# A change to a kernel

A Trainium2 kernel in raw Bass. Each change is traced through the code before it is run; then its result is given, and at the end why.

## The inputs

From the reference program:

~~~python
kernel_name = 'mk_hybrid_d4_jaxref_r8_8521d3'
~~~

The reference program's inputs, by name, type and shape:

~~~text
L0_attn_a_X: float32 [8, 512, 128]
L0_attn_a_Wq: float32 [128, 128]
L0_attn_a_Wv: float32 [128, 128]
L0_attn_a_q_norm_w: float32 [16, 8]
L0_attn_a_v_norm_w: float32 [16, 8]
L0_attn_b_Wq: float32 [128, 128]
L0_attn_b_Wk: float32 [128, 128]
L0_attn_b_Wv: float32 [128, 128]
L0_ffn_gate_w: float32 [8, 128]
L0_ffn_expert_bias: float32 [8]
L0_ffn_w_up: float32 [8, 512, 128]
L0_ffn_w_down: float32 [8, 128, 512]
L1_attn_a_Wqkv: float32 [128, 384]
L1_attn_a_bqkv: float32 [384]
L1_attn_a_Wout: float32 [128, 128]
L1_attn_a_bout: float32 [128]
L1_attn_b_Wk: float32 [128, 128]
L1_attn_b_Wq: float32 [128, 128]
L1_attn_b_Wv: float32 [128, 128]
L1_ffn_Wg: float32 [128, 8]
L1_ffn_bg: float32 [8]
L1_ffn_W1: float32 [8, 128, 512]
L1_ffn_b1: float32 [8, 512]
L1_ffn_W2: float32 [8, 512, 128]
L1_ffn_b2: float32 [8, 128]
L2_attn_a_Wq: float32 [128, 128]
L2_attn_a_bq: float32 [128]
L2_attn_a_Wk: float32 [128, 128]
L2_attn_a_bk: float32 [128]
L2_attn_a_Wv: float32 [128, 128]
L2_attn_a_bv: float32 [128]
L2_attn_a_Wo: float32 [128, 128]
L2_attn_a_bo: float32 [128]
L2_attn_b_w_qkv: float32 [128, 384]
L2_attn_b_w_proj: float32 [128, 128]
L2_attn_b_b_proj: float32 [128]
L2_attn_b_ln_gamma: float32 [128]
L2_attn_b_ln_beta: float32 [128]
L2_ffn_w_gate: float32 [352, 128]
L2_ffn_w_up: float32 [352, 128]
L2_ffn_w_down: float32 [128, 352]
L3_attn_a_qkv_w: float32 [384, 128]
L3_attn_a_qkv_b: float32 [384]
L3_attn_a_proj_w: float32 [128, 128]
L3_attn_a_proj_b: float32 [128]
L3_attn_b_w_norm_in: float32 [128]
L3_attn_b_w_norm_out: float32 [128]
L3_attn_b_router_w1: float32 [128, 64]
L3_attn_b_router_w2: float32 [64, 3]
L3_attn_b_router_b2: float32 [3]
L3_attn_b_ttt_w1: float32 [128, 32]
L3_attn_b_ttt_b1: float32 [32]
L3_attn_b_ttt_w2: float32 [32, 32]
L3_attn_b_ttt_b2: float32 [32]
L3_attn_b_lambdas: float32 [8]
L3_attn_b_slr_wq1: float32 [128, 32]
L3_attn_b_slr_wq2: float32 [128, 32]
L3_attn_b_slr_wk1: float32 [128, 32]
L3_attn_b_slr_wk2: float32 [128, 32]
L3_attn_b_slr_wv: float32 [128, 32]
L3_attn_b_slr_wo: float32 [32, 128]
L3_attn_b_slr_lam: float32 []
L3_attn_b_landmarks: float32 [64, 128]
L3_attn_b_mix_w: float32 [256, 128]
L3_attn_b_bus_compress: float32 [128, 128]
L3_attn_b_bus_expand: float32 [128, 128]
L3_attn_b_bus_publish: float32 [128, 128]
L3_ffn_w_gate: float32 [352, 128]
L3_ffn_w_up: float32 [352, 128]
L3_ffn_w_down: float32 [128, 352]
~~~

## The kernel

This version passes the check below. Parts that the changes do not touch are left out, as marked.

~~~python
import math
from contextlib import ExitStack
import numpy as np
import concourse.bass as bass
from concourse import mybir
FP32 = mybir.dt.float32
BF16 = mybir.dt.bfloat16
I32 = mybir.dt.int32
U32 = mybir.dt.uint32
ALU = mybir.AluOpType
ACT = mybir.ActivationFunctionType
AX = mybir.AxisListType
B, S, D = 8, 512, 128
# ... lines 14 to 16 left out
H, HD = 16, 8
# ... lines 18 to 32 left out
class Signal:
    def __init__(self, sem):
        self.sem, self.base, self.per = sem, PRIME, 0
    def begin(self, per):
        self.per = per
# ... lines 38 to 41 left out
    def upto(self, n):
        return self.base + n
    def end(self, rounds):
        self.base += rounds * self.per
class Chain:
    def __init__(self, signal, eng, i, passed=None):
        self.s, self.eng, self.i, self.k, self.passed = signal, eng, i, 0, passed
    def link(self, ins):
        self.k += 1
        ins.then_inc(self.s.sem, 1)
        self.eng.wait_ge(self.s.sem, self.s.at(self.i, self.k))
        if self.passed is not None:
            self.eng.sem_inc(self.passed, 1)
    def close(self):
        assert self.k <= self.s.per, (self.k, self.s.per)
        if self.s.per > self.k:
            self.eng.sem_inc(self.s.sem, self.s.per - self.k)
class Core:
    def __init__(self, nc, ctx):
        self.nc, self.ctx = nc, ctx
# ... lines 62 to 65 left out
    def begin(self, **per):
        out = []
        for name, n in per.items():
            s = self.signals[name]
            s.begin(n)
            out.append(s)
        return out
# ... lines 73 to 77 left out
        self.sem, self.count = core.ctx.enter_context(core.nc.semaphore(name)), 0
# ... lines 79 to 108 left out
def load_stage(core, dram):
    nc = core.nc
    core.pool_passed = core.ctx.enter_context(nc.semaphore("pool_passed"))
    core.w = {}
    core.X = core.sb("X", [P, NT, D])
    core.XN = core.sb("XN", [P, NT, D])
    core.XNT = core.sb("XNT", [P, NT * P])
    core.identf = core.sb("identf", [P, P])
    core.identb = core.sb("identb", [P, P], BF16)
    core.mask_qk = core.sb("mask_qk", [P, P], BF16)
    core.mask_kq = core.sb("mask_kq", [P, P], BF16)
    core.pair_q = core.sb("pair_q", [P, P], BF16)
    core.pair_k = core.sb("pair_k", [P, P], BF16)
    core.ones_rows = core.sb("ones_rows", [24, S], BF16)
    core.pick_rows = core.sb("pick_rows", [3 * 32, B, P], BF16)
    core.keep_kq = core.sb("keep_kq", [P, P])
    core.ones = core.sb("ones", [P, P])
    core.iota8 = core.sb("iota8", [P, 8])
    core.minus_half = core.sb("minus_half", [P, 8])
    core.grid_base = core.sb("grid_base", [P, 1])
    core.w_inT = core.sb("w_inT", [P, 2 * HID])
    core.w_outT = core.sb("w_outT", [P, 3, D])
    core.onesb = core.sb("onesb", [P, P], BF16)
    core.earlier = core.sb("earlier", [P, P], BF16)
    core.rank8 = core.sb("rank8", [P, 8])
    core.tri8 = core.sb("tri8", [P, 8, 8])
    core.iota_blocks = core.sb("iota_blocks", [P, ROUTED])
    core.zeros = core.sb("zeros", [P, D])
    core.rows_in = nc.dram_tensor("rows_in", [2 * ROUTED * P, D], FP32).ap()
    core.rows_out = nc.dram_tensor("rows_out", [2 * ROUTED * P, D], FP32).ap()
    core.cleared = Landed(core, "rows_cleared")
    core.clears = 4
    core.scattered = [Landed(core, f"scattered{h}") for h in range(2)]
    core.fetched = [Landed(core, f"fetched{k}") for k in range(3)]
    core.stored = [Landed(core, f"rows_stored{h}") for h in range(2)]
    core.gathered = [Landed(core, f"gathered{b}") for b in range(B)]
    core.room_up = core.sb("room_up", [P, 8, S])
    core.room_down = core.sb("room_down", [P, 8, TB, D])
    core.pieces_stored = [Landed(core, f"{n}_pieces_stored") for n in "qk"]
    core.stack_ready = [Landed(core, f"stack_ready{half}") for half in range(2)]
    core.max_placed = [Landed(core, f"max_placed{half}") for half in range(2)]
    core.ones_placed = Landed(core, "ones_placed")
    core.loads2 = core.ctx.enter_context(nc.semaphore("weights2_loaded"))
    core.work_base = None
    made = core.ctx.enter_context(nc.semaphore("constants_made"))
    done = core.ctx.enter_context(nc.semaphore("x_loaded"))
    core.loads = core.ctx.enter_context(nc.semaphore("weights_loaded"))
    core.dram, core.loads2_count = dram, 0
    dram_now = {name: src for name, src in dram.items() if name not in LATER}
    core.loads_pending = 16 * (len(dram_now) - 1)
# ... lines 159 to 161 left out
    with nc.Block() as block:
        @block.sync
        def _(sp):
            sp.dma_start(core.X[:, :, :], token_view(dram["X"])).then_inc(done, 16)
            for name, src in dram_now.items():
                if name != "X":
                    dst = core.w[name][tuple(slice(0, x) for x in src.shape)]
                    sp.dma_start(dst, src).then_inc(core.loads, 16)
            sp.wait_ge(done, 16)
        @block.vector
        def _(dve):
            for s in core.signals.values():
                dve.sem_inc(s.sem, PRIME)
        @block.gpsimd
        def _(pool):
# ... lines 177 to 212 left out
            pool.memset(core.grid_base[:, :], GRID_BASE).then_inc(made, 1)
# ... lines 214 to 228 left out
def store_stage(core, out):
    nc = core.nc
    stored = core.ctx.enter_context(nc.semaphore("stored"))
    with nc.Block() as block:
        @block.sync
        def _(sp):
            sp.dma_start(token_view(out), core.X[:, :, :]).then_inc(stored, 16)
            sp.wait_ge(stored, 16)
def norm_stage(core, name, turned=True):
    nc = core.nc
    with ExitStack() as ctx:
# ... lines 240 to 242 left out
        rstd = ctx.enter_context(nc.sbuf_tensor(f"{name}_rstd", [P, 2, TB], FP32))
        ps = ctx.enter_context(nc.psum_tensor(f"{name}_ps", [P, 4, S], FP32))
        sig = core.begin(dve_step=1, stats_ready=1, rstd_ready=1, norm_ready=1, pool_norm_ready=1, normT_in_psum=1,
                         normT_ready=1)
        dve_step, stats_ready, rstd_ready, norm_ready, pool_norm_ready, normT_in_psum, normT_ready = sig
        block = ctx.enter_context(nc.Block())
# ... lines 249 to 251 left out
            def _(sp):
                sp.wait_ge(core.loads, pending)
# ... lines 254 to 260 left out
        def _(dve):
            ch = Chain(dve_step, dve, 0)
            for b in range(B + 1):
                u = b % 2
                if b < B:
                    for t in range(TB):
                        st = dve.bn_stats(stats[:, u, t, :], core.X[:, b * TB + t, :])
                    ch.link(st)
                    if b >= 2:
                        dve.wait_ge(pool_norm_ready.sem, pool_norm_ready.upto(b - 1))
                    for t in range(TB):
                        ag = dve.bn_aggr(mv[:, u, t, :], stats[:, u, t, :])
                    ch.link(ag)
                    dve.tensor_scalar(var[:, u, :], mv[:, u, :, 1], LN_EPS, None, ALU.add).then_inc(stats_ready.sem, 1)
                if b > 0:
                    normalise(dve, b - 1, (0, 1)).then_inc(norm_ready.sem, 1)
            dve_step.per = ch.k
        @block.gpsimd
        def _(pool):
            for b in range(B):
                u = b % 2
                pool.wait_ge(stats_ready.sem, stats_ready.upto(b + 1))
                if b >= 2:
                    pool.wait_ge(norm_ready.sem, norm_ready.upto(b - 1))
                pool.tensor_tensor(rstd[:, u, :], var[:, u, :], core.minus_half[:, 0:TB], ALU.pow).then_inc(rstd_ready.sem, 1)
                normalise(pool, b, (2, 3)).then_inc(pool_norm_ready.sem, 1)
        if turned:
            @block.tensor
            def _(pe):
                for b in range(B):
                    if b >= 4:
                        pe.wait_ge(normT_ready.sem, normT_ready.upto(b - 3))
                    pe.wait_ge(norm_ready.sem, norm_ready.upto(b + 1))
                    for t in range(TB):
                        if t == 2:
                            pe.wait_ge(pool_norm_ready.sem, pool_norm_ready.upto(b + 1))
                        tr = pe.transpose(ps[:, b % 4, t * P:(t + 1) * P], core.XN[:, b * TB + t, :], core.identf[:, :])
                    tr.then_inc(normT_in_psum.sem, 1)
            @block.scalar
            def _(act):
                for b in range(B):
                    act.wait_ge(normT_in_psum.sem, normT_in_psum.upto(b + 1))
                    act.activation(core.XNT[:, b * S:(b + 1) * S], ps[:, b % 4, :], ACT.Copy).then_inc(normT_ready.sem, 1)
    for s in sig[1:5]:
        s.per = B
    for s in sig[5:]:
        s.per = B * turned
    core.end(1, sig)
class RowNorm:
    def __init__(self, core, sb, banks, passes=1):
        self.core, self.banks, self.passes = core, banks, passes
# ... lines 312 to 316 left out
        self.sig = core.begin(row_stats_ready=B, row_rstd_ready=B, row_bias_ready=B, row_norm_ready=B, rowT_in_psum=B, rowT_ready=B)
# ... lines 318 to 336 left out
    def normalise(self, act, b):
        act.wait_ge(self.bias_ready.sem, self.bias_ready.upto(b + 1))
        for n in range(b % B * TB, (b % B + 1) * TB):
            e = act.activation(self.core.XN[:, n, :], self.core.X[:, n, :], ACT.Identity, bias=self.shift[:, n:n + 1],
                               scale=self.rstd[:, n:n + 1])
        e.then_inc(self.norm_ready.sem, 1)
    def normalise_tile(self, act, b, t):
# ... lines 344 to 346 left out
        e = act.activation(self.core.XN[:, n, :], self.core.X[:, n, :], ACT.Identity, bias=self.shift[:, n:n + 1],
                           scale=self.rstd[:, n:n + 1])
# ... lines 349 to 371 left out
def heads_attention_stage(core, name, w, wo=None, bo=None, qk_bias=None, v_bias=None, rope=None, eps=0.0,
                          out_norm=None, grouped=False, carry=False):
    nc = core.nc
    scale = 1.0 if grouped else 1.0 / math.sqrt(HD)
# ... lines 376 to 384 left out
    ALL = B * STEPS
# ... lines 386 to 391 left out
    with ExitStack() as ctx:
# ... lines 393 to 433 left out
        sig = core.begin(spare_ready=1, spare_read=1, first_piece=1, q_pieces_ready=1, k_pieces_ready=1, scores_ready=1, scores_read=1,
# ... lines 435 to 442 left out
        if grouped:
            flat_stored = own.enter_context(nc.semaphore(f"{name}_flat_stored"))
            regrouped = [own.enter_context(nc.semaphore(f"{name}_{n}_regrouped")) for n in "qk"]
        block = ctx.enter_context(nc.Block())
# ... lines 447 to 516 left out
        def _(sp):
            def store_pieces(n, a):
                sp.wait_ge(pieces_ready[a].sem, pieces_ready[a].upto(n + 1))
                if n >= 1:
                    for half in range(2):
                        sp.wait_ge(stack_ready[half].sem, stack_ready[half].after(4 * n))
# ... lines 523 to 526 left out
            def place_stack(n, half):
                for a in range(2):
                    sp.wait_ge(pieces_stored[a].sem, pieces_stored[a].after(PLACES * (n + 1)))
                if n >= 2:
                    sp.wait_ge(scoresT_ready.sem, scoresT_ready.upto((n - 2) * STEPS + (2 * half + 2) * L))
                for a, dst in enumerate((qs[n % 2], ks[n % 2])):
                    for hh in range(2):
                        sp.dma_start(dst[64 * hh:64 * hh + STACK, 4 * half:4 * half + 4, :],
                                     stack[a, :, 2 * hh + half].rearrange("k d c s -> k d (c s)")).then_inc(stack_ready[half].sem, 16)
            def place_max(n):
                b, half = n // 2, n % 2
                sp.wait_ge(spare_read.sem, spare_read.upto(use["max", n] + 1))
                for hh in range(2):
                    sp.dma_start(qs[b % 2][64 * hh + M_ROW:64 * hh + M_ROW + 3, 4 * half:4 * half + 4, :],
                                 mT[12 * hh:12 * hh + 12, :]).then_inc(max_placed[half].sem, 16)
# ... lines 542 to 678 left out
        def _(act):
            def exponentials(T, b, g, l):
# ... lines 681 to 685 left out
                act.activation(probs(n % 3, c, 0)[:, 2 * p:2 * p + 2, :], ps_t[:, :, 0:width[c]],
                               ACT.Exp, scale=scale).then_inc(probs_ready.sem, 1)
# ... lines 688 to 817 left out
        def _(dve):
# ... lines 819 to 828 left out
            def split_maxima(n):
                b, half = n // 2, n % 2
                dve.wait_ge(scores_read.sem, scores_read.upto(b * STEPS + (2 * half + 2) * L))
# ... lines 832 to 851 left out
            def subtract_first(what, n):
# ... lines 853 to 856 left out
                dve.tensor_tensor(turn[a][1][:, :], ps_x[:, :], piece[a][0][:, :], ALU.subtract).then_inc(spare_read.sem, 1)
# ... lines 858 to 957 left out
    spare_ready.per = spare_read.per = len(use)
    scores_ready.per = scores_read.per = scoresT_ready.per = probs_ready.per = ALL
    probs_kept.per = ALL * causal
    max_ready.per = 2 * B
    q_pieces_ready.per = k_pieces_ready.per = B
    first_piece.per = 2 * B * (rope is None and not grouped)
    pv_ready.per, pv_read.per = B * QUADS * NC, B * QUADS
    bias_added.per = B * out_normed
    stats_ready.per = rstd_ready.per = B * out_normed
    out_ready.per = B * (out_normed or grouped)
    out_read.per = B
    v_ready.per = B * grouped
# ... lines 970 to 976 left out
def batch_norm_stage(core, name):
    nc = core.nc
    with ExitStack() as ctx:
# ... lines 980 to 992 left out
        sig = core.begin(dve_step=1, stats_ready=1, out_ready=1, sum_ready=1, rstd_ready=1, row_bias_ready=1, norm_ready=B)
        dve_step, stats_ready, out_ready, sum_ready, rstd_ready, shift_ready, norm_ready = sig
        made = ctx.enter_context(nc.semaphore(f"{name}_made"))
        block = ctx.enter_context(nc.Block())
# ... lines 997 to 999 left out
        def _(dve):
            ch = Chain(dve_step, dve, 0)
            dve.memset(average[:, :], 1.0 / P).then_inc(made, 1)
            for b in range(B):
                for t in range(TB):
                    e = dve.bn_stats(stats[:, b, t, :], core.XN[:, b * TB + t, :])
            ch.link(e)
            for b in range(B):
                e = dve.bn_aggr(mv[:, b, :], stats[:, b, :, :].rearrange("p t s -> p (t s)"))
            ch.link(e)
            dve.tensor_copy(both[:, 0, :], mv[:, :, 0])
            ch.link(dve.tensor_tensor(sq[:, :], mv[:, :, 0], mv[:, :, 0], ALU.mult))
            dve.tensor_tensor(both[:, 1, :], sq[:, :], mv[:, :, 1], ALU.add).then_inc(stats_ready.sem, 1)
            dve.wait_ge(out_ready.sem, out_ready.upto(1))
            ch.link(dve.tensor_copy(mean[:, :, :], ps[:, :, :]))
            ch.link(dve.tensor_tensor(msq[:, :], mean[:, 0, :], mean[:, 0, :], ALU.mult))
            ch.link(dve.tensor_tensor(var[:, :], mean[:, 1, :], msq[:, :], ALU.subtract))
            dve.tensor_scalar(var[:, :], var[:, :], LN_EPS, None, ALU.add).then_inc(sum_ready.sem, 1)
            dve.wait_ge(rstd_ready.sem, rstd_ready.upto(1))
            dve.scalar_tensor_tensor(shift[:, :], mean[:, 0, :], -1.0, rstd[:, :], ALU.mult, ALU.mult).then_inc(shift_ready.sem, 1)
            for b in range(B):
                dve.wait_ge(norm_ready.sem, norm_ready.upto(b + 1))
                e = dve.tensor_tensor(batch(core.X, b), batch(core.X, b), batch(core.XN, b), ALU.add)
            ch.link(e)
            dve_step.per = ch.k
        @block.gpsimd
        def _(pool):
            pool.wait_ge(sum_ready.sem, sum_ready.upto(1))
            pool.tensor_tensor(rstd[:, :], var[:, :], core.minus_half[:, 0:1].broadcast_to([P, B]), ALU.pow).then_inc(rstd_ready.sem, 1)
        @block.tensor
        def _(pe):
            pe.wait_ge(made, 1)
            pe.wait_ge(stats_ready.sem, stats_ready.upto(1))
            pe.matmul(ps[:, :, :].rearrange("p a b -> p (a b)"), average[:, :], both[:, :, :].rearrange("p a b -> p (a b)"),
                      start=True, stop=True).then_inc(out_ready.sem, 1)
        @block.scalar
        def _(act):
            act.wait_ge(shift_ready.sem, shift_ready.upto(1))
            for b in range(B):
                act.activation(batch(core.XN, b), batch(core.XN, b), ACT.Identity, bias=shift[:, b:b + 1],
                               scale=rstd[:, b:b + 1]).then_inc(norm_ready.sem, 1)
    core.end(1, sig)
def single_head_attention_stage(core, name, w):
    nc = core.nc
    scale = 1.0 / math.sqrt(D)
    with ExitStack() as ctx:
# ... lines 1046 to 1062 left out
        sig = core.begin(dve_step=1, qT_in_psum=B + 1, qT_ready=B + 1, tokens_in_psum=B, v_ready=B, scores_ready=B * TB,
# ... lines 1064 to 1066 left out
        block = ctx.enter_context(nc.Block())
# ... lines 1068 to 1129 left out
        def _(act):
# ... lines 1131 to 1140 left out
            act.activation(wqk[:, :], ps_q[:, 0:D], ACT.Copy, scale=scale).then_inc(qT_ready.sem, 1)
# ... lines 1142 to 1159 left out
        def _(pool):
            for i in range(-2, B + 2):
                if 0 <= i + 2 < B:
                    rows.roots(pool, i + 2)
                if 0 <= i - 2 < B:
                    b = i - 2
                    pool.wait_ge(out_read.sem, out_read.upto(b + 1))
                    x = core.X[:, b * TB:(b + 1) * TB, :]
                    pool.tensor_tensor(x, x, y[b % 2][:, :, :], ALU.add).then_inc(out_added.sem, 1)
# ... lines 1169 to 1204 left out
def linear_attention_stage(core, name, w, masks, v_scale):
    nc = core.nc
    ROWS, WAVES = 4, 4
    ALL = B * WAVES
    with ExitStack() as ctx:
# ... lines 1210 to 1230 left out
        sig = core.begin(dve_step=1, v_zeroed=1, tokens_in_psum=1, squares_ready=1, sums_ready=1, roots_ready=1, v_ready=1,
# ... lines 1232 to 1236 left out
        block = ctx.enter_context(nc.Block())
# ... lines 1238 to 1324 left out
        def _(sp):
            for rows in (core.rows_in, core.rows_out):
                for k in range(core.clears // 2):
                    n = 2 * ROUTED * P // (core.clears // 2)
                    sp.dma_start(rows[k * n:(k + 1) * n, :].rearrange("(k p) d -> p k d", p=P),
                                 core.zeros[:, :].rearrange("p (a d) -> p a d", a=1).broadcast_to([P, n // P, D])).then_inc(core.cleared.sem, 16)
        @block.scalar
        def _(act):
            def squares(b):
# ... lines 1334 to 1336 left out
                act.activation(sq[:, :, :], ps_p[:, :, :], ACT.Square).then_inc(squares_ready.sem, 1)
# ... lines 1338 to 1348 left out
            def read_output(b):
                act.wait_ge(pv_ready.sem, pv_ready.upto((b + 1) * WAVES))
                act.activation(oT[:, :], ps_o[:, :], ACT.Copy, scale=v_scale).then_inc(oT_ready.sem, 1)
# ... lines 1352 to 1462 left out
    v_zeroed.per = 2
    kT_ready.per = scores_ready.per = scores_copied.per = upper_kept.per = lower_kept.per = pv_ready.per = ALL
    for s in (tokens_in_psum, squares_ready, sums_ready, roots_ready, v_ready, qT_in_psum, qT_ready, state_in_psum, state_ready,
              oT_ready, back_in_psum, out_ready, out_added):
        s.per = B
    core.end(1, sig)
def batch_attention_stage(core, name, w, bias, wo, bo):
    nc = core.nc
    scale = HD ** -0.5
    TURNS, HALF = TB, B // 2
# ... lines 1473 to 1475 left out
    with ExitStack() as ctx:
# ... lines 1477 to 1506 left out
        sig = core.begin(dve_step=1, pool_step=1, stats_ready=TURNS, rstd_ready=TURNS, shifted_ready=TURNS, norm_ready=TURNS,
# ... lines 1508 to 1514 left out
        block = ctx.enter_context(nc.Block())
# ... lines 1516 to 1539 left out
        def _(pe):
            def token_transposes(i):
                pe.wait_ge(norm_ready.sem, norm_ready.upto(i + 1))
                for n in range(2):
                    if i >= 1:
                        pe.wait_ge(xT_ready.sem, xT_ready.upto(2 * (i - 1) + n + 1))
# ... lines 1546 to 1550 left out
            def projections(i):
                if i == 0:
                    pe.wait_ge(weight_ready.sem, weight_ready.upto(2))
                for b in range(B):
                    if b % HALF == 0:
                        pe.wait_ge(xT_ready.sem, xT_ready.upto(2 * i + b // HALF + 1))
# ... lines 1557 to 1578 left out
            def att_transposes(i):
                pe.wait_ge(attn_ready.sem, attn_ready.upto(i + 1))
                for n in range(2):
                    pe.wait_ge(xT_ready.sem, xT_ready.upto(2 * min(i + 2, TURNS - 1) + n + 1))
# ... lines 1583 to 1608 left out
        def _(act):
            def normalise(i):
                act.wait_ge(shift_ready.sem, shift_ready.upto(i + 1))
                for b in range(B):
                    a = act.activation(core.XN[:, tile(b, i), :], core.X[:, tile(b, i), :], ACT.Identity,
                                       bias=shift[:, i, b:b + 1], scale=rstd[:, i, b:b + 1])
                a.then_inc(norm_ready.sem, 1)
            def read_tokens(i):
                if i >= 2:
                    act.wait_ge(proj_in_psum.sem, proj_in_psum.upto(B * (i - 1)))
                for n in range(2):
                    act.wait_ge(xT_in_psum.sem, xT_in_psum.upto(2 * i + n + 1))
                    act.activation(xT[i % 2][:, HALF * n:HALF * (n + 1), :], ps_t[n][:, :, :], ACT.Copy).then_inc(xT_ready.sem, 1)
# ... lines 1622 to 1627 left out
            def exponentials(i):
                act.wait_ge(scores_ready.sem, scores_ready.upto(i + 1))
                x = e[i % 2][:, :, :, :]
                act.activation(x, x, ACT.Exp, scale=scale).then_inc(probs_ready.sem, 1)
# ... lines 1632 to 1691 left out
        def _(dve):
# ... lines 1693 to 1709 left out
            def scores(i):
# ... lines 1711 to 1720 left out
                dve.tensor_tensor(e[i % 2][:, :, :, :], sc[:, :, :, :],
                                  top[:, :, :].rearrange("p b (h a) -> p b h a", a=1).broadcast_to([P, B, H, B]),
                                  ALU.subtract).then_inc(scores_ready.sem, 1)
# ... lines 1724 to 1776 left out
def mixer_stage(core, name, w, meanT):
    nc = core.nc
    DH, SLOTS, NR = 32, 64, 3
    RMS_EPS = 1.1920929e-07
    scale, land_scale = 1.0 / math.sqrt(DH), 1.0 / math.sqrt(D)
    ALL = NT
    with ExitStack() as ctx:
# ... lines 1784 to 1830 left out
        sig = core.begin(dve_step=1, pool_step=1, stats_ready=1, rstd_ready=1, norm_ready=1, pool_norm_ready=1, normT_in_psum=1,
# ... lines 1832 to 1841 left out
        started = ctx.enter_context(nc.semaphore(f"{name}_started"))
        block = ctx.enter_context(nc.Block())
# ... lines 1844 to 1959 left out
        def _(act):
# ... lines 1961 to 1984 left out
            def read_context(b):
# ... lines 1986 to 1990 left out
                act.activation(ctxT[:, :], ps_x[:, :], ACT.Copy, scale=weight[:, b:b + 1]).then_inc(context_ready.sem, 1)
# ... lines 1992 to 1999 left out
            def route_hidden():
                act.wait_ge(route_in_psum.sem, route_in_psum.upto(1))
                act.activation(hidden[:, :], ps_x[0:SLOTS, 0:B], ACT.Silu, scale=1.0 / S).then_inc(silu_ready.sem, 1)
# ... lines 2003 to 2043 left out
        def _(pool):
# ... lines 2045 to 2091 left out
            pool_step.per = ch.k
        @block.vector
        def _(dve):
            ch = Chain(dve_step, dve, 0)
# ... lines 2096 to 2108 left out
            def rescale(b):
# ... lines 2110 to 2113 left out
                for t in range(TB):
                    e = dve.tensor_scalar(xr[u][:, t, :], core.X[:, b * TB + t, :], mv[:, u, t, 0:1], rstd[:, u, 1, t:t + 1],
                                          ALU.subtract, ALU.mult)
# ... lines 2117 to 2191 left out
            dve_step.per = ch.k
# ... lines 2193 to 2195 left out
        s.per = B
    for s in (scores_ready, max_ready, probs_ready, ratio_ready, diag_ready, attn_ready, attnT_in_psum, attnT_ready):
        s.per = ALL
    route_in_psum.per = 4
    core.end(1, sig)
def bus_stage(core, name, w, meanT):
    nc = core.nc
    with ExitStack() as ctx:
# ... lines 2204 to 2211 left out
        in_psum = ctx.enter_context(nc.semaphore(f"{name}_in_psum"))
        copied = ctx.enter_context(nc.semaphore(f"{name}_copied"))
        block = ctx.enter_context(nc.Block())
        @block.tensor
        def _(pe):
            pe.matmul(ps_c[:, :], w["l3b_bus"][:, 0:D], meanT[:, :], start=True, stop=True).then_inc(in_psum, 1)
            pe.wait_ge(copied, 1)
            pe.matmul(ps_p[:, :], w["l3b_bus"][:, D:2 * D], summary[:, :], start=True, stop=True).then_inc(in_psum, 1)
            pe.wait_ge(copied, 2)
            for b in range(B):
                mm = pe.matmul(ps_y[:, b, :], published[:, b, :], w["l3b_bus"][:, 2 * D:3 * D], start=True, stop=True)
            mm.then_inc(in_psum, 1)
        @block.vector
        def _(dve):
            dve.wait_ge(in_psum, 1)
            dve.tensor_copy(summary[:, :], ps_c[:, :]).then_inc(copied, 1)
            dve.wait_ge(in_psum, 2)
            dve.tensor_copy(published[:, :, :], ps_p[:, :].rearrange("p (b a) -> p b a", a=1).broadcast_to([P, B, P])).then_inc(copied, 1)
            dve.wait_ge(in_psum, 3)
            dve.tensor_scalar(y[:, :, :], ps_y[:, :, :], 0.1, None, ALU.mult).then_inc(copied, 1)
            dve.wait_ge(copied, 3)
            x = core.X[:, :, :].rearrange("p (b t) d -> p b t d", b=B)
            dve.tensor_tensor(x, x, y[:, :, :].rearrange("p b (a d) -> p b a d", a=1).broadcast_to([P, B, TB, D]),
                              ALU.add).then_inc(copied, 1)
def routed_experts_stage(core, name, w, bias, up, down, top2=False, b1=None, b2=None):
    nc = core.nc
    NE, NC = 8, 4
    K = 2 if top2 else 1
    HALVES, HT = 2, NT // 2
    HB = HT * K + NE
    GROUP = 4
    HG = HB // GROUP
    ALL, RING = HALVES * HG, 3
    TILES = B // HALVES
    with ExitStack() as ctx:
# ... lines 2247 to 2262 left out
        blocks = sb("blocks", [P, HALVES, NE])
        upto = sb("upto", [P, HALVES, NE, NE])
# ... lines 2265 to 2295 left out
        sig = core.begin(dve_step=1, proj_in_psum=1, shifted_ready=1, exp_ready=1, chosen_ready=1, counts_in_psum=1, slots_ready=1,
                         owners_ready=1, b1_ready=1, xT_in_psum=1, xT_ready=1, up_ready=1, act_ready=1, down_ready=1, down_read=1,
                         stats_ready=1, roots_ready=1, own_up_ready=1)
        (dve_step, proj_in_psum, shifted_ready, exp_ready, chosen_ready, counts_in_psum, slots_ready, owners_ready, b1_ready,
         xT_in_psum, xT_ready, up_ready, act_ready, down_ready, down_read, stats_ready, roots_ready, own_up_ready) = sig
        cleared, scattered, fetched, stored, gathered = core.cleared, core.scattered, core.fetched, core.stored, core.gathered
        rows_in, rows_out = core.rows_in, core.rows_out
        block = ctx.enter_context(nc.Block())
# ... lines 2304 to 2315 left out
        def _(sp):
            def fetch(G):
                if G % HG == 0:
                    sp.wait_ge(scattered[G // HG].sem, scattered[G // HG].after(HT * K))
                if G >= RING:
                    sp.wait_ge(xT_in_psum.sem, xT_in_psum.upto(G - RING + 1))
                sp.dma_start(x_in[G % RING][:, :, :], group_rows(rows_in, G)).then_inc(fetched[G % RING].sem, 16)
            def store(G):
                sp.wait_ge(down_read.sem, down_read.upto(G + 1))
                sp.dma_start(group_rows(rows_out, G), y[G % 2][:, :, :]).then_inc(stored[G % 2].sem, 16)
            for G in range(RING - 1):
                fetch(G)
            for G in range(ALL):
                if G + RING - 1 < ALL:
                    fetch(G + RING - 1)
                store(G)
        @block.gpsimd
        def _(pool):
            for b in range(B):
                rows.roots(pool, b)
            pool.wait_ge(cleared.sem, 16 * core.clears)
            def scatter(h):
                for t in range(h * HT, (h + 1) * HT):
                    for k in range(K):
                        if h > 0:
                            pool.wait_ge(up_ready.sem, up_ready.upto((h - 1) * HB + (t - h * HT) * K + k + 1))
                        pool.indirect_dma_start(rows_in[:, :], bass.IndirectOffsetOnAxis(slot_u[k][:, t:t + 1], 0),
                                                core.XN[:, t, :], None).then_inc(scattered[h].sem, 16)
            def gather(h):
                for k in range(2):
                    pool.wait_ge(stored[k].sem, stored[k].after(HG * (h + 1) // 2))
                for t in range(h * HT, (h + 1) * HT):
                    for k in range(K):
                        if h + 1 < HALVES:
                            pool.wait_ge(up_ready.sem, up_ready.upto((h + 1) * HB + (t - h * HT) * K + k + 1))
                        pool.indirect_dma_start(back[h][k][:, t - h * HT, :], None, rows_out[:, :],
                                                bass.IndirectOffsetOnAxis(slot_u[k][:, t:t + 1], 0)).then_inc(gathered[t // TB].sem, 16)
            pool.wait_ge(slots_ready.sem, slots_ready.upto(1))
            scatter(0)
            scatter(1)
            gather(0)
            gather(1)
        @block.tensor
        def _(pe):
# ... lines 2360 to 2378 left out
            def transposes(G):
                pe.wait_ge(fetched[G % RING].sem, fetched[G % RING].after(G // RING + 1))
                if G >= 2:
                    pe.wait_ge(xT_ready.sem, xT_ready.upto(G - 1))
# ... lines 2383 to 2386 left out
            def up_product(j):
                G, k = j // GROUP, j % GROUP
                owners[j] = pe.value_load(owner_i[0:1, j:j + 1], min_val=0, max_val=NE - 1)
                if k == 0:
                    pe.wait_ge(xT_ready.sem, xT_ready.upto(G + 1))
                pe.wait_ge(own_up_ready.sem, own_up_ready.upto(j + 1))
                if j >= 4:
                    pe.wait_ge(act_ready.sem, act_ready.upto(j - 3))
# ... lines 2395 to 2397 left out
                mm.then_inc(up_ready.sem, 1)
            def down_product(j):
                G, k = j // GROUP, j % GROUP
                e = owners.pop(j)
                pe.wait_ge(act_ready.sem, act_ready.upto(j + 1))
# ... lines 2403 to 2424 left out
        def _(act):
# ... lines 2426 to 2438 left out
            for j in range(ALL * GROUP):
                act.wait_ge(up_ready.sem, up_ready.upto(j + 1))
# ... lines 2441 to 2444 left out
                else:
                    for c in range(NC):
                        a = act.activation(hT[j % 3][:, c, :], ps_u[j % 4][:, c, :], ACT.Gelu,
                                           bias=b1_block[:, j // HB, j % HB, c:c + 1])
                a.then_inc(act_ready.sem, 1)
# ... lines 2450 to 2456 left out
        def _(dve):
            ch = Chain(dve_step, dve, 0)
# ... lines 2459 to 2471 left out
            ch.link(dve.tensor_tensor(logits[:, :, :], ps_l[:, :, :],
                                      bias[:, :].rearrange("p (a e) -> p a e", a=1).broadcast_to([P, NT, NE]), ALU.add))
            if top2:
                ch.link(dve.tensor_reduce(row_max[:, :], logits[:, :, :], AX.X, ALU.max))
                dve.tensor_tensor(logits[:, :, :], logits[:, :, :], over_experts(row_max[:, :]), ALU.subtract).then_inc(shifted_ready.sem, 1)
# ... lines 2477 to 2496 left out
            ch.link(dve.tensor_reduce(blocks[:, :, :], over[:, :, :, :], AX.X, ALU.add))
            for h in range(HALVES):
                e = dve.tensor_tensor(upto[:, h, :, :], blocks[:, h, :].rearrange("p (a e) -> p a e", a=1).broadcast_to([P, NE, NE]),
# ... lines 2500 to 2502 left out
            ch.link(dve.tensor_tensor(base[:, :, :], block_end[:, :, :], blocks[:, :, :], ALU.subtract))
# ... lines 2504 to 2546 left out
            def read_xT(G):
                dve.wait_ge(xT_in_psum.sem, xT_in_psum.upto(G + 1))
                if G >= 2:
                    dve.wait_ge(up_ready.sem, up_ready.upto((G - 1) * GROUP))
                dve.tensor_copy(xT[G % 2][:, :, :], ps_t[G % 2][:, :, :]).then_inc(xT_ready.sem, 1)
# ... lines 2552 to 2556 left out
            def combine(b):
# ... lines 2558 to 2583 left out
                for t in range(TB):
                    e = dve.tensor_scalar(part[0][:, t, :], part[0][:, t, :], mv[:, t, 0:1], rstd[:, t:t + 1], ALU.subtract, ALU.mult)
                ch.link(e)
                ch.link(dve.tensor_tensor(xb, xb, part[0], ALU.add))
            def fetch_up(j):
                if j >= 3:
                    dve.wait_ge(up_ready.sem, up_ready.upto(j - 2))
# ... lines 2591 to 2607 left out
            dve_step.per = ch.k
    shifted_ready.per = exp_ready.per = int(top2)
    b1_ready.per = int(b1 is not None)
    xT_in_psum.per = xT_ready.per = down_read.per = ALL
    own_up_ready.per = up_ready.per = act_ready.per = down_ready.per = ALL * GROUP
    stats_ready.per = roots_ready.per = B * top2
    core.end(1, sig)
# ... lines 2615 to 2625 left out
        def _(sp):
            for name, room in ((f"{layer}_up", core.room_up), (f"{layer}_down", core.room_down)):
                core.w[name] = room
                src = core.dram[name]
                sp.dma_start(room[tuple(slice(0, x) for x in src.shape)], src).then_inc(core.loads2, 16)
                core.loads2_count += 16
# ... lines 2632 to 2640 left out
BLOCK = 16
HID = 352
CHUNKS = ((0, 128), (128, 256), (256, 352))
GRID_BASE = 1.2 * 2.0 ** 22
GRID_SCALE = math.sqrt(0.8 * 2.0 ** 22) / 2.12
def quantize(ch, dve, out, x, v, power, scale, inv):
    rows, blocks = scale.shape
    def wide(s):
        return s.rearrange("p (n a) -> p n a", a=1).broadcast_to([rows, blocks, BLOCK])
    ch.link(dve.tensor_reduce(scale, x, AX.X, ALU.max, apply_absolute_value=True))
    ch.link(dve.tensor_scalar(scale, scale, 1.0 / 6.0, 1e-12, ALU.mult, ALU.max))
    ch.link(dve.reciprocal(inv, scale))
    ch.link(dve.tensor_scalar(inv, inv, 1.0 - 2.0 ** -23, None, ALU.mult))
    ch.link(dve.tensor_tensor(v, x, wide(inv), ALU.mult))
# ... lines 2655 to 2657 left out
    ch.link(dve.tensor_tensor(v, v, power, ALU.subtract))
    return dve.tensor_tensor(out, v, wide(scale), ALU.mult)
def quantized_weights_stage(core, name, w_in, w_out):
# ... lines 2661 to 2663 left out
    with ExitStack() as ctx:
# ... lines 2665 to 2670 left out
        scale = sb("scale", [P, 64])
# ... lines 2672 to 2674 left out
        sig = core.begin(dve_step=32, quant_ready=2, quantT_in_psum=1)
        dve_step, quant_ready, quantT_in_psum = sig
        block = ctx.enter_context(nc.Block())
        @block.vector
        def _(dve):
            ch = Chain(dve_step, dve, 0)
            quantize(ch, dve, a[0:R, :, :], w_in[0:R, :, :].rearrange("p t (n c) -> p (t n) c", c=BLOCK),
                     v[0:R, :, :], power[0:R, :, :], scale[0:R, :], inv[0:R, :]).then_inc(quant_ready.sem, 1)
            dve.wait_ge(quant_ready.sem, quant_ready.at(0, 1))
            quantize(ch, dve, b[:, :, :], w_out[:, :].rearrange("p (n c) -> p n c", c=BLOCK),
                     v[:, 0:22, :], power[:, 0:22, :], scale[:, 0:22], inv[:, 0:22]).then_inc(quant_ready.sem, 1)
            dve.wait_ge(quantT_in_psum.sem, quantT_in_psum.at(0, 1))
            for n in range(2):
                dve.tensor_copy(w_inT[:, n * HID:(n + 1) * HID], ps_in[n][:, :])
            for c, (lo, hi) in enumerate(CHUNKS):
                dve.tensor_copy(w_outT[0:hi - lo, c, :], ps_out[c][0:hi - lo, :])
            ch.close()
        @block.tensor
        def _(pe):
            pe.wait_ge(quant_ready.sem, quant_ready.at(0, 2))
            aw = a[:, :, :].rearrange("p (t n) c -> p t (n c)", t=8)
            for t in range(8):
                pe.transpose(ps_in[t // 4][:, (t % 4) * R:(t % 4 + 1) * R], aw[0:R, t, :], core.identf[0:R, 0:R])
            bw = b[:, :, :].rearrange("p n c -> p (n c)")
            for c, (lo, hi) in enumerate(CHUNKS):
                tr = pe.transpose(ps_out[c][0:hi - lo, :], bw[:, lo:hi], core.identf[:, :])
            tr.then_inc(quantT_in_psum.sem, 1)
    core.end(1, sig)
def quantized_ffn_stage(core, name):
# ... lines 2704 to 2706 left out
    ALL = NT // T2
    NX, NH = T2 * D // BLOCK, T2 * HID // BLOCK
    W = T2 * P
    with ExitStack() as ctx:
# ... lines 2711 to 2714 left out
        x_scale = [sb(f"x_scale{u}", [P, 2 * NX]) for u in range(2)]
        x_inv = [sb(f"x_inv{u}", [P, 2 * NX]) for u in range(2)]
        x_v = [sb(f"x_v{u}", [P, NX, BLOCK]) for u in range(2)]
        x_step = [sb(f"x_step{u}", [P, NX, BLOCK]) for u in range(2)]
        xq = [sb(f"xq{u}", [P, T2, D]) for u in range(2)]
        xT = [sb(f"xT{u}", [P, W]) for u in range(2)]
        sg = [sb(f"sg{u}", [P, HID]) for u in range(T2)]
        h = sb("h", [P, T2, HID])
        scale = [sb(f"scale{u}", [P, NH]) for u in range(2)]
        inv = sb("inv", [P, NH])
        v = [sb(f"v{u}", [P, NH, BLOCK]) for u in range(2)]
        square = [sb(f"square{u}", [P, NH, BLOCK]) for u in range(2)]
        hq = [sb(f"hq{u}", [P, T2, HID]) for u in range(2)]
        hT = [sb(f"hT{u}", [P, 3, W]) for u in range(2)]
        ps_x = psum("ps_x", [P, W])
# ... lines 2730 to 2741 stand in the diff
        def blocks(x):
            return x.rearrange("p t (n c) -> p (t n) c", c=BLOCK)
        def x_tiles(u):
# ... lines 2745 to 2774 stand in the diff
            def scales_x(b):
                sc, i = x_scale[b % 2][:, :], x_inv[b % 2][:, :]
                if b >= 2:
                    dve.wait_ge(xq_ready.sem, xq_ready.upto(2 * (b - 1)))
                ch.link(dve.tensor_reduce(sc, blocks(core.XN[:, b * TB:(b + 1) * TB, :]), AX.X, ALU.max, apply_absolute_value=True))
# ... lines 2780 to 2785 stand in the diff
                    dve.tensor_tensor(h[:, t, :], sg[t][:, :], ps_g[t][:, 1, 0:HID], ALU.mult).then_inc(mul_done.sem, 1)
            def divide_h(u):
                dve.wait_ge(mul_done.sem, mul_done.upto((u + 1) * T2))
                sc, i = scale[u % 2][:, :], inv[:, :]
                ch.link(dve.tensor_reduce(sc, blocks(h[:, :, :]), AX.X, ALU.max, apply_absolute_value=True))
                ch.link(dve.tensor_scalar(sc, sc, 1.0 / 6.0, 1e-12, ALU.mult, ALU.max))
                ch.link(dve.reciprocal(i, sc))
                ch.link(dve.tensor_scalar(i, i, 1.0 - 2.0 ** -23, None, ALU.mult))
                dve.tensor_tensor(v[u % 2][:, :, :], blocks(h[:, :, :]), wide(i, NH), ALU.mult).then_inc(v_ready.sem, 1)
            def round_h(u):
                dve.wait_ge(squares_ready.sem, squares_ready.upto(u + 1))
                if u >= 2:
                    dve.wait_ge(quantT_in_psum.sem, quantT_in_psum.upto(2 * (u - 1)))
                x, q = v[u % 2][:, :, :], square[u % 2][:, :, :]
                ch.link(dve.scalar_tensor_tensor(x, q, GRID_BASE, x, ALU.add, ALU.add))
                ch.link(dve.scalar_tensor_tensor(x, q, GRID_BASE, x, ALU.add, ALU.subtract, reverse1=True))
                dve.tensor_tensor(blocks(hq[u % 2][:, :, :]), x, wide(scale[u % 2][:, :], NH), ALU.mult).then_inc(quant_ready.sem, 1)
            def add(u):
                x = core.X[:, u * T2:(u + 1) * T2, :]
                dve.wait_ge(out_ready.sem, out_ready.upto(u + 1))
# ... lines 2806 to 2819 stand in the diff
            add(ALL - 1)
            dve_step.per = ch.k
        @block.tensor
        def _(pe):
            def transpose_x(u):
                pe.wait_ge(xq_ready.sem, xq_ready.upto(u + 1))
                if u >= 1:
                    pe.wait_ge(xT_ready.sem, xT_ready.upto(u))
                for t in range(T2):
                    tr = pe.transpose(ps_x[:, t * P:(t + 1) * P], xq[u % 2][:, t, :], core.identf[:, :])
                tr.then_inc(xqT_in_psum.sem, 1)
            def input_products(u):
                pe.wait_ge(xT_ready.sem, xT_ready.upto(u + 1))
                for t in range(T2):
                    if u >= 1:
                        pe.wait_ge(mul_done.sem, mul_done.upto((u - 1) * T2 + t + 1))
# ... lines 2836 to 2838 left out
                    mm.then_inc(up_ready.sem, 1)
# ... lines 2840 to 2859 left out
                transpose_x(u)
                input_products(u)
            transpose_x(3)
            for u in range(ALL):
                transpose_h(u)
                if u + 3 < ALL:
                    input_products(u + 3)
                output_products(u)
                if u + 4 < ALL:
                    transpose_x(u + 4)
        @block.scalar
# ... lines 2871 to 2879 stand in the diff
            def read_xT(u):
                act.wait_ge(xqT_in_psum.sem, xqT_in_psum.upto(u + 1))
                if u >= 2:
                    act.wait_ge(up_ready.sem, up_ready.upto((u - 1) * T2))
                act.activation(xT[u % 2][:, :], ps_x[:, :], ACT.Copy).then_inc(xT_ready.sem, 1)
            def gates(u):
                for t in range(T2):
                    act.wait_ge(up_ready.sem, up_ready.upto(u * T2 + t + 1))
                    act.activation(sg[t][:, :], ps_g[t][:, 0, 0:HID], ACT.Silu).then_inc(act_ready.sem, 1)
            def read_hT(u):
                act.wait_ge(quantT_in_psum.sem, quantT_in_psum.upto(2 * u + 1))
                if u >= 2:
                    act.wait_ge(out_ready.sem, out_ready.upto(u - 1))
                act.activation(hT[u % 2][:, 0:2, :], ps_h[:, 0, :].rearrange("p (c s) -> p c s", s=W),
                               ACT.Copy).then_inc(quantT_ready.sem, 1)
                act.wait_ge(quantT_in_psum.sem, quantT_in_psum.upto(2 * u + 2))
                lo, hi = CHUNKS[2]
                act.activation(hT[u % 2][0:hi - lo, 2, :], ps_h[0:hi - lo, 1, 0:W], ACT.Copy).then_inc(quantT_ready.sem, 1)
            steps_x(0)
            steps_x(1)
            read_xT(0)
            gates(0)
            steps_x(2)
            read_xT(1)
            squares(0)
            gates(1)
            steps_x(3)
            read_xT(2)
            squares(1)
            gates(2)
            for u in range(ALL):
                if u + 3 < ALL:
                    read_xT(u + 3)
                read_hT(u)
                if u + 4 < ALL:
                    steps_x(u + 4)
                if u + 2 < ALL:
                    squares(u + 2)
                if u + 3 < ALL:
                    gates(u + 3)
    x_inv_ready.per = B
    for s in (x_v_ready, x_step_ready, xq_ready, xqT_in_psum, xT_ready, v_ready, squares_ready, quant_ready, out_ready, out_read):
        s.per = ALL
    for s in (up_ready, act_ready, mul_done, quantT_in_psum, quantT_ready):
        s.per = 2 * ALL
    core.end(1, sig)
def layer2_ffn(core, name, first):
    if first:
        quantized_weights_stage(core, name + "_w", core.w["l2f_in"], core.w["l2f_out"])
# ... lines 2929 to 2935 left out
def attention_program(nc, dram, out, stages):
    with ExitStack() as ctx:
        core = Core(nc, ctx)
        for name in SIGNALS:
            core.signals[name] = Signal(ctx.enter_context(nc.semaphore(name)))
# ... lines 2941 to 2998 left out
def lay_out(a):
# ... lines 3000 to 3006 left out
    hh, half, d, c4 = np.meshgrid(np.arange(2), np.arange(2), np.arange(HD), np.arange(4), indexing="ij")
    head = 2 * (4 * half + c4) + hh
# ... lines 3009 to 3017 left out
    ch = np.arange(D)
# ... lines 3019 to 3079 left out
~~~

## The check

Each version is built for the chip and then run in the instruction-level simulator with its race detector on. The run must end, and the outputs must be finite and agree with the reference within bounds. A version can fail by a data race, a semaphore race, a deadlock, NaN or inf, wrong values, a read of memory that it has not written, or a refusal by the build. The simulator fills memory that was never written with NaN and refuses most reads of bytes that still belong to an earlier tile.

## Change 1, to the kernel above

~~~diff
--- before.py
+++ after.py
@@ -2730,12 +2730,11 @@
         ps_g = [psum(f"ps_g{n}", [P, 2, S]) for n in range(T2)]
         ps_h = psum("ps_h", [P, 2, S])
         ps_o = psum("ps_o", [P, T2, D])
-        sig = core.begin(dve_step=1, pool_step=1, x_inv_ready=1, x_v_ready=1, x_step_ready=1, xq_ready=1, xqT_in_psum=1, xT_ready=1,
+        sig = core.begin(dve_step=1, x_inv_ready=1, x_v_ready=1, x_step_ready=1, xq_ready=1, xqT_in_psum=1, xT_ready=1,
                          up_ready=1, act_ready=1, mul_done=1, v_ready=1, squares_ready=1, quant_ready=1, quantT_in_psum=1,
                          quantT_ready=1, out_ready=1, out_read=1)
-        (dve_step, pool_step, x_inv_ready, x_v_ready, x_step_ready, xq_ready, xqT_in_psum, xT_ready, up_ready, act_ready, mul_done,
+        (dve_step, x_inv_ready, x_v_ready, x_step_ready, xq_ready, xqT_in_psum, xT_ready, up_ready, act_ready, mul_done,
          v_ready, squares_ready, quant_ready, quantT_in_psum, quantT_ready, out_ready, out_read) = sig
-        x_squared = ctx.enter_context(nc.semaphore(f"{name}_x_squared"))
         block = ctx.enter_context(nc.Block())
         def wide(s, n):
             return s.rearrange("p (n a) -> p n a", a=1).broadcast_to([P, n, BLOCK])
@@ -2745,30 +2744,6 @@
             return core.XN[:, u * T2:(u + 1) * T2, :]
         def half(u):
             return slice(u % 2 * NX, (u % 2 + 1) * NX)
-        @block.gpsimd
-        def _(pool):
-            ch = Chain(pool_step, pool, 0)
-            def divide_x(u):
-                pool.wait_ge(x_inv_ready.sem, x_inv_ready.upto(u // 2 + 1))
-                if u >= 2:
-                    pool.wait_ge(xq_ready.sem, xq_ready.upto(u - 1))
-                pool.tensor_tensor(x_v[u % 2][:, :, :], blocks(x_tiles(u)), wide(x_inv[u // 2 % 2][:, half(u)], NX),
-                                   ALU.mult).then_inc(x_v_ready.sem, 1)
-            def round_x(u):
-                pool.wait_ge(x_step_ready.sem, x_step_ready.upto(u + 1))
-                if u >= 2:
-                    pool.wait_ge(xqT_in_psum.sem, xqT_in_psum.upto(u - 1))
-                x, p = x_v[u % 2][:, :, :], x_step[u % 2][:, :, :]
-                ch.link(pool.tensor_tensor(x, x, p, ALU.add))
-                ch.link(pool.tensor_tensor(x, x, p, ALU.subtract))
-                pool.tensor_tensor(blocks(xq[u % 2][:, :, :]), x, wide(x_scale[u // 2 % 2][:, half(u)], NX),
-                                   ALU.mult).then_inc(xq_ready.sem, 1)
-            divide_x(0)
-            for u in range(ALL):
-                if u + 1 < ALL:
-                    divide_x(u + 1)
-                round_x(u)
-            pool_step.per = ch.k
         @block.vector
         def _(dve):
             ch = Chain(dve_step, dve, 0)
@@ -2780,6 +2755,21 @@
                 ch.link(dve.tensor_scalar(sc, sc, 1.0 / 6.0, 1e-12, ALU.mult, ALU.max))
                 ch.link(dve.reciprocal(i, sc))
                 dve.tensor_scalar(i, i, 1.0 - 2.0 ** -23, None, ALU.mult).then_inc(x_inv_ready.sem, 1)
+            def divide_x(u):
+                if u >= 2:
+                    dve.wait_ge(xq_ready.sem, xq_ready.upto(u - 1))
+                dve.wait_ge(x_inv_ready.sem, x_inv_ready.upto(u // 2 + 1))
+                dve.tensor_tensor(x_v[u % 2][:, :, :], blocks(x_tiles(u)), wide(x_inv[u // 2 % 2][:, half(u)], NX),
+                                  ALU.mult).then_inc(x_v_ready.sem, 1)
+            def round_x(u):
+                dve.wait_ge(x_step_ready.sem, x_step_ready.upto(u + 1))
+                if u >= 2:
+                    dve.wait_ge(xqT_in_psum.sem, xqT_in_psum.upto(u - 1))
+                x, q = x_v[u % 2][:, :, :], x_step[u % 2][:, :, :]
+                ch.link(dve.scalar_tensor_tensor(x, q, GRID_BASE, x, ALU.add, ALU.add))
+                ch.link(dve.scalar_tensor_tensor(x, q, GRID_BASE, x, ALU.add, ALU.subtract, reverse1=True))
+                dve.tensor_tensor(blocks(xq[u % 2][:, :, :]), x, wide(x_scale[u // 2 % 2][:, half(u)], NX),
+                                  ALU.mult).then_inc(xq_ready.sem, 1)
             def multiply(u):
                 for t in range(T2):
                     dve.wait_ge(act_ready.sem, act_ready.upto(u * T2 + t + 1))
@@ -2806,14 +2796,25 @@
                 dve.tensor_tensor(x, x, ps_o[:, :, :], ALU.add).then_inc(out_read.sem, 1)
             scales_x(0)
             scales_x(1)
+            divide_x(0)
+            divide_x(1)
+            for u in range(4):
+                round_x(u)
+                divide_x(u + 2)
+                if u == 1:
+                    scales_x(2)
             multiply(0)
             divide_h(0)
             for u in range(ALL):
                 if u + 1 < ALL:
                     multiply(u + 1)
                     divide_h(u + 1)
-                if u % 2 == 0 and u // 2 + 2 < B:
-                    scales_x(u // 2 + 2)
+                if u + 4 < ALL:
+                    round_x(u + 4)
+                if u % 2 == 1 and u // 2 + 3 < B:
+                    scales_x(u // 2 + 3)
+                if u + 6 < ALL:
+                    divide_x(u + 6)
                 round_h(u)
                 if u >= 1:
                     add(u - 1)
@@ -2871,9 +2872,7 @@
         def _(act):
             def steps_x(u):
                 act.wait_ge(x_v_ready.sem, x_v_ready.upto(u + 1))
-                act.activation(x_step[u % 2][:, :, :], x_v[u % 2][:, :, :], ACT.Square, scale=GRID_SCALE).then_inc(x_squared, 1)
-                act.wait_ge(x_squared, u + 1)
-                act.activation(x_step[u % 2][:, :, :], x_step[u % 2][:, :, :], ACT.Identity, bias=core.grid_base[:, :]).then_inc(x_step_ready.sem, 1)
+                act.activation(x_step[u % 2][:, :, :], x_v[u % 2][:, :, :], ACT.Square, scale=GRID_SCALE).then_inc(x_step_ready.sem, 1)
             def squares(u):
                 act.wait_ge(v_ready.sem, v_ready.upto(u + 1))
                 act.activation(square[u % 2][:, :, :], v[u % 2][:, :, :], ACT.Square, scale=GRID_SCALE).then_inc(squares_ready.sem, 1)
~~~

### Trace

1. The diff, in order.
 - Hunk 1: `pool_step` leaves `core.begin` and the unpacking. The semaphore `x_squared` is no longer created.
 - Hunk 2: the whole gpsimd block goes, with `divide_x`, `round_x` and their chain.
 - Hunk 3: `divide_x` and `round_x` become vector functions over `x_v`, `x_step`, `xq`, `x_scale` and `x_inv`. They touch `xq_ready`, `x_inv_ready`, `x_v_ready`, `x_step_ready` and `xqT_in_psum`.
 - Hunk 4: the vector schedule gains a prologue of divides and rounds before `multiply(0)`. In the main loop it gains `round_x(u + 4)` and `divide_x(u + 6)`, and `scales_x` moves.
 - Hunk 5: `steps_x` on the scalar engine becomes one Square into `x_step`, and the bias pass is dropped.

2. Sizes. B = 8 and S = 512 with 128 partitions give TB = 4 and NT = 32. `gates` indexes `sg[t]` and `ps_g[t]` over T2, `scales_x(b)` covers one batch as two units, and `u // 2` picks the batch, so T2 = 2 and ALL = 16.

3. Names. `begin` and the unpacking both lose `pool_step`, and both now list 17 signals in the same order: `dve_step`, `x_inv_ready`, `x_v_ready`, and so on to `out_read`. The printed uses of `pool_step` and `x_squared` go in the same diff. No name is left dangling in the printed lines.

4. Arithmetic. Before, `x_step` held the square plus `grid_base`, and Pool computed x + p and then x - p. Now `x_step` holds only the square, and `dve.scalar_tensor_tensor(x, q, GRID_BASE, x, ALU.add, ALU.add)` forms (q + GRID_BASE) + x. The second instruction, with `reverse1=True`, forms x - (q + GRID_BASE). `GRID_BASE` is the value that load_stage puts into `grid_base`. The same roundings occur, so no value is lost. The operands are one tensor, an immediate and a second tensor, all in SBUF and over all partitions, the form `round_h` uses. Both tensors start in the same quadrant, so the Vector hang condition does not arise.

5. First vector trips. `scales_x(0)` and `scales_x(1)` have no `xq_ready` wait, and they bring `x_inv_ready` to 2. `divide_x(0)` waits for 1, writes `x_v[0]`, and `x_v_ready` becomes 1. `divide_x(1)` writes `x_v[1]`, and `x_v_ready` becomes 2. Is the scale read before it lands? The last writer of `x_inv` raises `x_inv_ready`, and the divide waits on it. The earlier writes of `x_scale` are covered by `ch.link`. That is ordered.

6. Prologue u = 0. `round_x(0)` waits for `x_step_ready` 1, which comes from `steps_x(0)`, the first scalar call. It rewrites `x_v[0]` in place after the scalar read completed, with a link after each step, and raises `xq_ready` to 1. `divide_x(2)` waits for `xq_ready` 1 and `x_inv_ready` 2, then overwrites `x_v[0]`, and `x_v_ready` becomes 3. Could it overtake the read of `x_v[0]` by the last tensor_tensor? No, because `xq_ready` is raised by that instruction itself.

7. Prologue u = 1. `round_x(1)` waits for `x_step_ready` 2, from `steps_x(1)`. `divide_x(3)` waits for `xq_ready` 2, and `x_v_ready` becomes 4. `scales_x(2)` waits for `xq_ready` 2, so both readers of `x_scale[0]` are finished. The readers of `x_inv[0]` finished through `x_v_ready`, the scalar Square and `x_step_ready`. No race is found here.

8. Prologue u = 2. `round_x(2)` needs `x_step_ready` 3 and `xqT_in_psum` 1. Scalar order is `steps_x(0)`, `steps_x(1)`, `read_xT(0)`, `gates(0)`, `steps_x(2)`. `read_xT(0)` needs `transpose_x(0)`, which needs `xq_ready` 1, already met. `gates(0)` needs `up_ready` 1 and 2 from `input_products(0)`, whose `mul_done` wait applies only for u >= 1. The middle of the tensor prologue is left out, but the visible pair `transpose_x(u)`, `input_products(u)` and the known waits allow this. `steps_x(2)` then needs `x_v_ready` 3, which is met. So `round_x(2)` can run, and `divide_x(4)` follows with `x_inv_ready` 3 from `scales_x(2)`.

9. Prologue u = 3. `round_x(3)` begins with `dve.wait_ge(x_step_ready.sem, x_step_ready.upto(u + 1))`, that is 4 increments. The fourth comes only from `steps_x(3)`. Where does that stand on the scalar queue? After `steps_x(2)` the printed calls are `read_xT(1)`, `squares(0)`, `gates(1)`, `steps_x(3)`. The diff leaves those lines unchanged.

10. `squares(0)` opens with `act.wait_ge(v_ready.sem, v_ready.upto(u + 1))`, that is 1. The only increment of `v_ready` in the printed code is the last instruction of `divide_h`. `divide_h(0)` is called after the `for u in range(4)` loop and after `multiply(0)`. The vector engine is stopped at `round_x(3)` inside that loop. So the vector engine waits for `steps_x(3)`, the scalar engine waits at `squares(0)` for `divide_h(0)`, and `divide_h(0)` lies behind `round_x(3)`. The Trainium skill's page on PSUM states that the ScalarE and VectorE queues are strict FIFO, so neither engine can step past its own wait.

11. Is there another source for the missing increments? `x_step_ready` is raised only in `steps_x`, once per call, so it stands at 3. Its `upto` adds to `base`, which `end` advances only after the stage, so no earlier stage lends a count. A second block lies on the same path: `gates(1)` needs `up_ready` 3, from `input_products(1)`, which waits `mul_done.upto((u - 1) * T2 + t + 1)`, the first product of `multiply(0)`. That also lies after the prologue loop. In the old code the Pool queue held `round_x(3)` apart from the vector queue, so `multiply(0)` and `divide_h(0)` could go on. That freedom left with the removed block.

12. Remaining places. In the main loop u = 0 would call `round_x(4)` and `divide_x(6)`, u = 1 `scales_x(3 + 0)`; none of these is reached. `x_step[u % 2]` is rewritten by `steps_x(u)` only after `x_v_ready` u + 1, hence after `round_x(u - 2)`. `xq[u % 2]` is rewritten after the `xqT_in_psum` wait for u - 1. Nothing fails earlier than step 10.

13. Weighing. In step 12, u = 1 gives `scales_x(u // 2 + 3)` = `scales_x(3)`, which agrees. The accesses before the stop are ordered, and operands look legal. The cycle of steps 9 and 10 does not depend on timing or on the lines left out: it would stop every schedule in the first pass through this stage. The forecast is a deadlock between the vector and scalar queues.

Verdict before the run: it deadlocks (chance of passing: 3 in 100).

### Result

The version deadlocked.

~~~text
DeadlockException: Deadlock detected!
simulate(): machine quiescent with 25 timeline(s) still parked — deadlock:
  Core 0: DVE waits for ACT, ACT waits for DVE.
  Core 0: DVE is stuck at I-38622 (EventSemaphore, just before kernel.py:2769): x_step_ready (Sem196) is 11 and must be >= 12. ACT I-39603 (Activation, kernel.py:2875) would add 1, but comes 3 instructions after I-39597, where ACT is stuck; 60 more instructions would add to it.
  Core 0: ACT is stuck at I-39597 (Activ
~~~

## Trying a fix

Steps 9 and 10 found it: `x_step_ready` 11 against 12 is the missing fourth increment, `steps_x(3)`, three instructions behind ACT's stop; ACT's text is cut. The repair must also free `round_x(4)`, waiting through `read_hT(0)` for `round_h(0)`, and `divide_x(6)`, waiting for the later `scales_x(3)`.

~~~diff
--- before.py
+++ after.py
@@ -2812,5 +2812,5 @@
                 if u + 4 < ALL:
                     round_x(u + 4)
-                if u % 2 == 1 and u // 2 + 3 < B:
+                if u % 2 == 0 and u // 2 + 3 < B:
                     scales_x(u // 2 + 3)
                 if u + 6 < ALL:
@@ -2901,7 +2901,7 @@
             steps_x(2)
             read_xT(1)
+            steps_x(3)
             squares(0)
             gates(1)
-            steps_x(3)
             read_xT(2)
             squares(1)
@@ -2910,7 +2910,7 @@
                 if u + 3 < ALL:
                     read_xT(u + 3)
-                read_hT(u)
                 if u + 4 < ALL:
                     steps_x(u + 4)
+                read_hT(u)
                 if u + 2 < ALL:
                     squares(u + 2)
~~~

`steps_x(3)` needs only `x_v_ready` 4, already given. In the loop `steps_x(u + 4)` needs `divide_x(u + 4)`, which ran earlier, and no longer waits for `round_h(u)`. `scales_x(3)` at u = 0 finds `xq_ready` 4 met and brings `x_inv_ready` to the 4 that `divide_x(6)` wants. `squares` stays ahead of the following `gates`, so the order on `h` is kept. The left-out waits of the tensor engine are the remaining risk; a pass is likely. Chance of passing: 87 in 100.

The patched version passed the check.

The run confirms that the patched order ends with correct values in the simulator; the patched version was not run on a chip. The patch cures the fault and keeps the rounding on the vector queue. It gives up issuing `read_hT(u)` ahead of `steps_x(u + 4)`. The link from `read_hT(0)` to `round_h(0)` runs through left-out `transpose_h` lines. No run tested any of the three hunks alone. Calling `round_h(u)` ahead of `round_x(u + 4)` might replace the third hunk, but not the other two; no run tested it.

## Why change 1 failed

The deciding rule is the PSUM page's: ScalarE and VectorE queues are strict FIFO. In the passing kernel the same scalar order was safe because `round_x` and `divide_x` ran on Pool, so the vector queue could go on to `divide_h(0)`, `round_h(0)` and the next `scales_x` while Pool waited.

A chip would hang too: the Trainium skill's page on debugging hangs names unsatisfiable waits as a cause.

The trace in hindsight. Steps 9 and 10 hold and decided the case. Step 11's second block, `gates(1)` needing `multiply(0)` through `mul_done`, is real by the code; the patched version lacks it because `steps_x(3)` now precedes `gates(1)`. Step 8 rested on a tensor prologue left out of the print.

Step 12 left the main loop untraced as unreached and so missed two more blocks: `steps_x(4)` behind `read_hT(0)`, and `divide_x(6)` at u = 0, which needs the `scales_x(3)` that the change issues only at u = 1.

To carry over. When work moves from its own queue into another engine's FIFO, list the engines' calls in order and check that no producer of an awaited count stands behind a wait that the waiting engine feeds, directly or through another engine, only by a later call. Check each moved wait's count against the calls already issued on its own queue as well.
